# A change to a kernel

A Trainium2 kernel in Tile. Each change is traced through the code before it is run; then its result is given, and at the end why.

## The inputs

The reference program's inputs, by name, type and shape:

~~~text
x: float32 [32, 128, 128]
ctx_2048: float32 [32, 128, 256]
itok_Bx1_68_817: int32 [32, 1]
g_xattn: float32 [1]
g_ffn: float32 [1]
L0_xattn_b: float32 [128]
L0_ffn_wi: float32 [512, 128]
L0_ffn_bi: float32 [512]
L0_ffn_wo: float32 [128, 512]
L0_ffn_bo: float32 [128]
L0_ffn_lora_A: float32 [8, 16, 128]
L0_ffn_lora_B: float32 [8, 512, 16]
L0_ffn_gate_w: float32 [8, 128]
L0_ffn_gate_b: float32 [8]
~~~

## The kernel

This version passes the check below. Lines that stand in the diff are not repeated here, as marked.

~~~python
from contextlib import ExitStack
import concourse.bass as bass
import concourse.tile as tile
from concourse import mybir
from concourse._compat import with_exitstack
from concourse.masks import make_identity
FP = mybir.dt.float32
I32 = mybir.dt.int32
AF = mybir.ActivationFunctionType
ALU = mybir.AluOpType
AX = mybir.AxisListType
# ... lines 12 to 19 stand in the diff
NFC = DFF // P
EPS = 1e-5
MASK_VALUE = -1.0e12
FP_MIN = 2.0**-126
@with_exitstack
def gated_cross_block_kernel(
    ctx: ExitStack,
    tc: tile.TileContext,
    x: bass.AP,
    ctx_kv: bass.AP,
    seq_len: bass.AP,
    g_xattn: bass.AP,
    g_ffn: bass.AP,
    b_row: bass.AP,
    b_col: bass.AP,
    wi_t: bass.AP,
    bi_c: bass.AP,
    wo_t: bass.AP,
    bo: bass.AP,
    a_t: bass.AP,
    b_t: bass.AP,
    gate_t: bass.AP,
    gate_b: bass.AP,
    out: bass.AP,
# ... lines 44 to 56 stand in the diff
    def load(g):
# ... lines 58 to 106 stand in the diff
    wo_sb = const.tile([P, NFC, D], FP, name="wo_sb")
    nc.scalar.dma_start(out=wo_sb, in_=wo_t.rearrange("(c p) d -> p c d", p=P))
    a_sb = const.tile([P, E * R], FP, name="a_sb")
    nc.scalar.dma_start(out=a_sb, in_=a_t)
    bt_sb = const.tile([P, DFF], FP, name="bt_sb")
    nc.scalar.dma_start(out=bt_sb, in_=b_t)
    gw_sb = const.tile([P, E], FP, name="gw_sb")
    nc.scalar.dma_start(out=gw_sb, in_=gate_t)
    gb_rep = const.tile([P, E], FP, name="gb_rep")
    nc.scalar.dma_start(out=gb_rep, in_=gate_b.to_broadcast([P, E]))
    bi_sb = const.tile([P, NFC], FP, name="bi_sb")
# ... lines 118 to 408 stand in the diff
    import concourse.tile as _tile
    from concourse import mybir as _mybir
    from concourse.bass_utils import run_bass_kernel_spmd as _run
    a = {k: _np.asarray(v) for k, v in inputs.items()}
    ins = {
        "x": a["x"],
        "ctx": a["ctx_2048"],
        "seq_len": a["itok_Bx1_68_817"].reshape(1, B),
        "g_xattn": a["g_xattn"].reshape(1, 1),
        "g_ffn": a["g_ffn"].reshape(1, 1),
        "b_row": a["L0_xattn_b"].reshape(1, S),
        "b_col": a["L0_xattn_b"].reshape(S, 1),
        "wi_t": a["L0_ffn_wi"].T,
        "bi_c": a["L0_ffn_bi"].reshape(NFC, P).T,
        "wo_t": a["L0_ffn_wo"].T,
        "bo": a["L0_ffn_bo"].reshape(1, D),
        "a_t": a["L0_ffn_lora_A"].reshape(E * R, D).T,
        "b_t": a["L0_ffn_lora_B"].transpose(0, 2, 1).reshape(E * R, DFF),
        "gate_t": a["L0_ffn_gate_w"].T,
        "gate_b": a["L0_ffn_gate_b"].reshape(1, E),
    }
    nc = _bacc.Bacc("TRN2", target_bir_lowering=False, num_devices=1)
    arrays, args = {}, []
    for name, v in ins.items():
        v = _np.ascontiguousarray(v)
        arrays[f"in_{name}_dram"] = v
        args.append(nc.dram_tensor(f"in_{name}_dram", v.shape, _mybir.dt.from_np(v.dtype), kind="ExternalInput").ap())
    args.append(nc.dram_tensor("out_0_dram", (B, S, D), FP, kind="ExternalOutput").ap())
    with _tile.TileContext(nc) as tc:
        gated_cross_block_kernel(tc, *args)
    r = _run(nc, [arrays], core_ids=[0])
    return r.results[0]["out_0_dram"]
~~~

## The check

Each version is built for the chip and then run in the instruction-level simulator with its race detector on. The run must end, and the outputs must be finite and agree with the reference within bounds. A version can fail by a data race, a semaphore race, a deadlock, NaN or inf, wrong values, a read of memory that it has not written, or a refusal by the build. The simulator fills memory that was never written with NaN and refuses most reads of bytes that still belong to an earlier tile. Tile gives a tile its slot at its first write; tiles of one tag take their slots in the order in which the code first writes them, while other ready work may be reordered; a deadlock over slots is found when the kernel is built.

## Change 1, to the kernel above

~~~diff
--- before.py
+++ after.py
@@ -12,8 +12,10 @@
 P = 128
 B, S, D = 32, 128, 128
 H, DH = 16, 8
-HB = 4
-NG = H // HB
+HS = 16
+NS = 4
+HB = 2
+HH = NS * HB
 GB = 4
 NGRP = B // GB
 E, R, DFF = 8, 16, 512
@@ -44,13 +46,17 @@
 ):
     nc = tc.nc
     const = ctx.enter_context(tc.tile_pool(name="const", bufs=1))
-    xin = ctx.enter_context(tc.tile_pool(name="xin", bufs=3))
-    grp = ctx.enter_context(tc.tile_pool(name="grp", bufs=2))
+    xin = ctx.enter_context(tc.tile_pool(name="xin", bufs=5))
+    kin = ctx.enter_context(tc.tile_pool(name="kin", bufs=4))
+    grp = ctx.enter_context(tc.tile_pool(name="grp", bufs=3))
     bat = ctx.enter_context(tc.tile_pool(name="bat", bufs=3))
     ep = ctx.enter_context(tc.tile_pool(name="ep", bufs=3))
-    ffp = ctx.enter_context(tc.tile_pool(name="ffp", bufs=3))
-    ps_big = ctx.enter_context(tc.tile_pool(name="ps_big", bufs=2, space=bass.MemoryType.PSUM))
-    ps_sm = ctx.enter_context(tc.tile_pool(name="ps_sm", bufs=4, space=bass.MemoryType.PSUM))
+    ffp = ctx.enter_context(tc.tile_pool(name="ffp", bufs=2))
+    ps_lg = ctx.enter_context(tc.tile_pool(name="ps_lg", bufs=1, space=bass.MemoryType.PSUM))
+    ps_lt = ctx.enter_context(tc.tile_pool(name="ps_lt", bufs=1, space=bass.MemoryType.PSUM))
+    ps_av = ctx.enter_context(tc.tile_pool(name="ps_av", bufs=1, space=bass.MemoryType.PSUM))
+    ps_sm = ctx.enter_context(tc.tile_pool(name="ps_sm", bufs=3, space=bass.MemoryType.PSUM))
+    ctx.enter_context(tc.manual_schedule())
     def small(shape, name):
         return ps_sm.tile(shape, FP, tag="sm", name=name)
     loaded = {}
@@ -58,49 +64,67 @@
         bs = slice(g * GB, (g + 1) * GB)
         xg = xin.tile([P, GB, D], FP, tag="xg", name=f"xg{g}")
         nc.sync.dma_start(out=xg, in_=x[bs].rearrange("b s d -> s b d"))
-        cg = xin.tile([P, GB, 2 * D], FP, tag="cg", name=f"cg{g}")
-        nc.sync.dma_start(out=cg, in_=ctx_kv[bs].rearrange("b s d -> s b d"))
-        loaded[g] = (xg, cg)
+        kg = kin.tile([P, GB, D], FP, tag="kg", name=f"kg{g}")
+        nc.sync.dma_start(out=kg, in_=ctx_kv[bs, :, 0:D].rearrange("b s d -> s b d"))
+        vg = kin.tile([P, GB, D], FP, tag="vg", name=f"vg{g}")
+        nc.sync.dma_start(out=vg, in_=ctx_kv[bs, :, D : 2 * D].rearrange("b s d -> s b d"))
+        loaded[g] = (xg, kg, vg)
     load(0)
-    ident = const.tile([P, P], FP, name="ident")
-    make_identity(nc, ident)
-    ones = const.tile([P, P], FP, name="ones")
-    nc.vector.memset(ones, 1.0)
-    nhalf = const.tile([P, GB], FP, name="nhalf")
-    nc.vector.memset(nhalf, -0.5)
-    kidx = const.tile([P, S], FP, name="kidx")
-    nc.gpsimd.iota(kidx, [[1, S]], base=0, channel_multiplier=0, allow_small_or_imprecise_dtypes=True)
-    pidx_i = const.tile([P, 1], I32, name="pidx_i")
-    nc.gpsimd.iota(pidx_i, [[1, 1]], base=0, channel_multiplier=1)
-    strip_i = const.tile([P, 2], I32, name="strip_i")
-    nc.vector.tensor_scalar(strip_i[:, 0:1], pidx_i, 31, None, ALU.bitwise_and)
-    nc.vector.tensor_scalar(strip_i[:, 1:2], strip_i[:, 0:1], 3, None, ALU.logical_shift_right)
-    strip = const.tile([P, 2], FP, name="strip")
-    nc.vector.tensor_copy(strip, strip_i)
-    pidx = const.tile([P, 1], FP, name="pidx")
-    nc.vector.tensor_copy(pidx, pidx_i)
-    head_mask = const.tile([P, HB], FP, name="head_mask")
-    nc.vector.tensor_scalar(head_mask, kidx[:, 0:HB], strip[:, 1:2], None, ALU.is_equal)
-    row_mask = const.tile([P, HB], FP, name="row_mask")
-    nc.vector.tensor_scalar(row_mask, kidx[:, 0:HB], strip[:, 0:1], None, ALU.is_equal)
-    rev = const.tile([P, E], FP, name="rev")
-    nc.vector.tensor_scalar(rev, kidx[:, 0:E], -1.0, float(E), ALU.mult, ALU.add)
     len_i = const.tile([P, B], I32, name="len_i")
     nc.scalar.dma_start(out=len_i, in_=seq_len.to_broadcast([P, B]))
-    b_rep = const.tile([P, S], FP, name="b_rep")
-    nc.scalar.dma_start(out=b_rep, in_=b_row.to_broadcast([P, S]))
     b_key = const.tile([P, 1], FP, name="b_key")
     nc.scalar.dma_start(out=b_key, in_=b_col)
     gates = const.tile([P, 2], FP, name="gates")
     nc.scalar.dma_start(out=gates[:, 0:1], in_=g_xattn.to_broadcast([P, 1]))
     nc.scalar.dma_start(out=gates[:, 1:2], in_=g_ffn.to_broadcast([P, 1]))
+    ident = const.tile([P, P], FP, name="ident")
+    make_identity(nc, ident)
+    nhalf = const.tile([P, GB], FP, name="nhalf")
+    nc.vector.memset(nhalf, -0.5)
+    kidx = const.tile([P, E], FP, name="kidx")
+    nc.gpsimd.iota(kidx, [[1, E]], base=0, channel_multiplier=0, allow_small_or_imprecise_dtypes=True)
+    pidx_i = const.tile([P, 1], I32, name="pidx_i")
+    nc.gpsimd.iota(pidx_i, [[1, 1]], base=0, channel_multiplier=1)
+    row_i = const.tile([P, 1], I32, name="row_i")
+    nc.vector.tensor_scalar(row_i, pidx_i, 31, None, ALU.bitwise_and)
+    row = const.tile([P, 1], FP, name="row")
+    nc.vector.tensor_copy(row, row_i)
+    pidx = const.tile([P, 1], FP, name="pidx")
+    nc.vector.tensor_copy(pidx, pidx_i)
+    head_mask = const.tile([P, HB], FP, name="head_mask")
+    nc.vector.tensor_scalar(head_mask[:, 0:1], row, float(HS), None, ALU.is_lt)
+    nc.vector.tensor_scalar(head_mask[:, 1:2], row, float(HS), None, ALU.is_ge)
+    rev = const.tile([P, E], FP, name="rev")
+    nc.vector.tensor_scalar(rev, kidx, -1.0, float(E), ALU.mult, ALU.add)
+    qpads, kpads, values = [], [], []
+    for i in range(2):
+        t = const.tile([P, GB, H, HS], FP, name=f"kpad{i}")
+        nc.gpsimd.memset(t, 0.0)
+        nc.gpsimd.memset(t.rearrange("p b h c -> p (b h) c")[:, :, DH], 1.0)
+        kpads.append(t)
+        t = const.tile([P, GB, H, HS], FP, name=f"qpad{i}")
+        nc.vector.memset(t, 0.0)
+        nc.vector.memset(t.rearrange("p b h c -> p (b h) c")[:, :, DH + 1], 1.0)
+        qpads.append(t)
+    for i in range(2):
+        t = const.tile([P, GB, H, 32], FP, name=f"values{i}")
+        nc.gpsimd.memset(t, 0.0)
+        for odd in range(2):
+            at = odd * (DH + 1) + DH
+            nc.gpsimd.memset(
+                t.rearrange("p b (h o) e -> p (b h) o e", o=2)[:, :, odd, at : at + 1], 1.0
+            )
+        values.append(t)
     tg = const.tile([P, 2], FP, name="tg")
     nc.scalar.activation(tg, gates, AF.Tanh)
     len_f = const.tile([P, B], FP, name="len_f")
     nc.vector.tensor_copy(len_f, len_i)
+    some = const.tile([P, B], FP, name="some")
+    nc.vector.tensor_scalar(some, len_f, 0.0, None, ALU.is_gt)
     bias_key = const.tile([P, B], FP, name="bias_key")
     nc.vector.tensor_scalar(bias_key, len_f, pidx, MASK_VALUE, ALU.is_le, ALU.mult)
     nc.vector.tensor_scalar(bias_key, bias_key, b_key, None, ALU.add)
+    nc.vector.tensor_tensor(bias_key, bias_key, some, ALU.mult)
     load(1)
     wi_sb = const.tile([P, DFF], FP, name="wi_sb")
     nc.scalar.dma_start(out=wi_sb, in_=wi_t)
@@ -118,291 +142,370 @@
     nc.scalar.dma_start(out=bi_sb, in_=bi_c)
     bo2 = const.tile([P, D], FP, name="bo2")
     nc.scalar.dma_start(out=bo2, in_=bo.to_broadcast([P, D]))
-    nc.vector.tensor_scalar(bo2, bo2, 2.0, None, ALU.mult)
-    nmax = []
-    for i in range(2):
-        t = const.tile([P, P], FP, name=f"nmax{i}")
-        nc.vector.memset(t, 0.0)
-        nmax.append(t)
-    values = []
-    for i in range(2):
-        t = const.tile([P, GB, H, 32], FP, name=f"values{i}")
-        nc.gpsimd.memset(t, 0.0)
-        nc.gpsimd.memset(t.rearrange("p b h e -> p (b h) e")[:, :, DH : DH + 1], 1.0)
-        values.append(t)
-    def inv_std(mv, times, name):
+    load(2)
+    def scale_and_shift(mv, times, flag, name):
         ve = grp.tile([P, GB], FP, tag="ve", name=f"ve_{name}")
         nc.gpsimd.tensor_scalar(ve, mv[:, :, 1], EPS, times, ALU.add, ALU.mult)
+        nm = grp.tile([P, GB], FP, tag="nm", name=f"nm_{name}")
+        nc.gpsimd.tensor_scalar(nm, mv[:, :, 0], -1.0, 1.0, ALU.mult, ALU.mult)
         rs = grp.tile([P, GB], FP, tag="rs_" + name[:2], name=f"rs_{name}")
         nc.gpsimd.tensor_tensor(rs, ve, nhalf, ALU.pow)
-        return rs
+        if flag is not None:
+            nc.gpsimd.tensor_tensor(rs, rs, flag, ALU.mult)
+        sh = grp.tile([P, GB], FP, tag="sh_" + name[:2], name=f"sh_{name}")
+        nc.gpsimd.tensor_tensor(sh, nm, rs, ALU.mult)
+        return rs, sh
     def moments(src, mv, i, name):
         st = bat.tile([P, 6], FP, tag="st", name=f"st_{name}")
         nc.vector.bn_stats(st, src)
         nc.vector.bn_aggr(mv[:, i, :], st)
     group = {}
-    def begin(g):
-        xg, cg = loaded[g]
-        mv = grp.tile([P, GB, 2], FP, tag="mv1", name=f"mv1_{g}")
-        for i in range(GB):
-            moments(xg[:, i, :], mv, i, f"a{g}_{i}")
-        rs = inv_std(mv, float(DH), f"q_{g}")
-        v1 = values[g % 2]
+    batch = {}
+    def query_moments(n):
+        g, i = divmod(n, GB)
+        if i == 0:
+            xg, kg, vg = loaded[g]
+            mv = grp.tile([P, GB, 2], FP, tag="mv1", name=f"mv1_{g}")
+            group[g] = dict(xg=xg, kg=kg, vg=vg, mv=mv, q=qpads[g % 2], k=kpads[g % 2], v=values[g % 2])
+        moments(group[g]["xg"][:, i, :], group[g]["mv"], i, f"a{n}")
+    def group_keys(g):
+        G = group[g]
+        G["rs"], G["sh"] = scale_and_shift(
+            G["mv"], float(DH), some[:, g * GB : (g + 1) * GB], f"q_{g}"
+        )
         nc.gpsimd.tensor_copy(
-            v1[:, :, :, 0:DH], cg[:, :, D : 2 * D].rearrange("p b (h e) -> p b h e", e=DH)
-        )
-        bm = grp.tile([P, GB, S], FP, tag="bm", name=f"bm_{g}")
-        nc.vector.tensor_tensor(
-            bm,
-            len_f[:, g * GB : (g + 1) * GB].unsqueeze(2).to_broadcast([P, GB, S]),
-            kidx.unsqueeze(1).to_broadcast([P, GB, S]),
-            ALU.is_le,
-        )
-        nc.vector.scalar_tensor_tensor(
-            bm, bm, MASK_VALUE, b_rep.unsqueeze(1).to_broadcast([P, GB, S]), ALU.mult, ALU.add
-        )
+            G["k"].rearrange("p b h c -> p (b h) c")[:, :, 0:DH],
+            G["kg"].rearrange("p b (h e) -> p (b h) e", e=DH),
+        )
+        nc.gpsimd.tensor_copy(
+            G["k"][:, :, :, DH + 1],
+            bias_key[:, g * GB : (g + 1) * GB].unsqueeze(2).to_broadcast([P, GB, H]),
+        )
+        nc.gpsimd.memset(G["q"].rearrange("p b h c -> p (b h) c")[:, :, DH], 0.0)
+    def group_values(g):
+        G = group[g]
+        v = G["v"].rearrange("p b (h o) e -> p (b h) (o e)", o=2)
+        step = 32 + DH + 1
+        for odd in range(2):
+            nc.gpsimd.tensor_scalar(
+                v[:, :, odd * step : odd * step + DH],
+                G["vg"].rearrange("p b (h o e) -> p (b h) o e", o=2, e=DH)[:, :, odd, :],
+                tg[:, 0:1], 1.0, ALU.mult, ALU.mult,
+            )
         x1 = grp.tile([P, GB, D], FP, tag="x1", name=f"x1_{g}")
         mv2 = grp.tile([P, GB, 2], FP, tag="mv2", name=f"mv2_{g}")
-        group[g] = dict(xg=xg, cg=cg, mv=mv, rs=rs, v1=v1, bm=bm, x1=x1, mv2=mv2)
-    batch = {}
-    def prepare(n):
-        g, i = divmod(n, GB)
-        G = group[g]
-        qn = bat.tile([P, D], FP, tag="qn", name=f"qn{n}")
-        nc.vector.tensor_scalar(
-            qn, G["xg"][:, i, :], G["mv"][:, i, 0:1], G["rs"][:, i : i + 1], ALU.subtract, ALU.mult
-        )
-        pt = small([P, 2, P], f"pt{n}")
-        nc.tensor.transpose(pt[:, 0, :], qn, ident)
-        nc.tensor.transpose(pt[:, 1, :], G["cg"][:, i, 0:D], ident)
-        qk = bat.tile([P, 2, P], FP, tag="qk", name=f"qk{n}")
-        nc.scalar.copy(qk, pt)
-        sp = bat.tile([P, 2, HB, P], FP, tag="sp", name=f"sp{n}")
-        nc.gpsimd.tensor_tensor(
-            sp,
-            qk.unsqueeze(2).to_broadcast([P, 2, HB, P]),
+        G.update(x1=x1, mv2=mv2)
+    def normalise(n):
+        g, i = divmod(n, GB)
+        G = group[g]
+        nc.scalar.activation(
+            G["q"][:, i, :, 0:DH], G["xg"][:, i, :].rearrange("p (h e) -> p h e", e=DH),
+            AF.Identity, scale=G["rs"][:, i : i + 1], bias=G["sh"][:, i : i + 1],
+        )
+    def half_of(t, i, c):
+        return t[:, i, c * HH : (c + 1) * HH, :].rearrange("p h c -> p (h c)")
+    def spread(engine, dst, src):
+        engine.tensor_tensor(
+            dst,
+            src.unsqueeze(2).to_broadcast([P, 2, HB, P]),
             head_mask.unsqueeze(1).unsqueeze(3).to_broadcast([P, 2, HB, P]),
             ALU.mult,
         )
-        batch[n] = dict(qk=qk, sp=sp)
-    def maxima(n):
-        g, i = divmod(n, GB)
-        bm, T = group[g]["bm"], batch[n]
-        nm = nmax[n % 2]
-        nm4 = nm.rearrange("p (g r) -> p g r", r=32)
-        for half in range(2):
-            lg = ps_big.tile([P, 2, HB, S], FP, tag="big", name=f"lg{n}_{half}")
-            for s in range(2):
-                r0 = 32 * (2 * half + s)
+    def turn(n):
+        g, i = divmod(n, GB)
+        G = group[g]
+        pt = small([P, 4, P], f"pt{n}")
+        for s, t in enumerate((G["k"], G["q"])):
+            for c in range(2):
+                nc.tensor.transpose(pt[:, 2 * s + c, :], half_of(t, i, c), ident)
+        kq = bat.tile([P, 4, P], FP, tag="kq", name=f"kq{n}", bufs=5)
+        nc.scalar.copy(kq, pt)
+        ks = bat.tile([P, 2, HB, P], FP, tag="ks", name=f"ks{n}")
+        spread(nc.gpsimd, ks, kq[:, 0:2, :])
+        batch[n] = dict(kq=kq, ks=ks)
+    def logits(n, half):
+        T = batch[n]
+        lg = ps_lg.tile([P, NS, HB, S], FP, tag="lg", name=f"lg{n}_{half}")
+        T["lg", half] = lg
+        return [
+            lambda r=slice(32 * s, 32 * s + 32), s=s: nc.tensor.matmul(
+                lg[:, s], lhsT=T["kq"][r, 2 + half, :], rhs=T["ks"][r, half], start=True, stop=True
+            )
+            for s in range(NS)
+        ]
+    def maxima(n, half):
+        g, i = divmod(n, GB)
+        lg = batch[n].pop(("lg", half))
+        nc.vector.tensor_reduce(
+            group[g]["q"][:, i, half * HH : (half + 1) * HH, DH],
+            lg.rearrange("p s j k -> p (s j) k"), AX.X, ALU.max, negate=True,
+        )
+    def turn_again(n):
+        g, i = divmod(n, GB)
+        pq = small([P, 2, P], f"pq{n}")
+        for c in range(2):
+            nc.tensor.transpose(pq[:, c, :], half_of(group[g]["q"], i, c), ident)
+        qs = bat.tile([P, 2, HB, P], FP, tag="qs", name=f"qs{n}")
+        spread(nc.vector, qs, pq)
+        batch[n]["qs"] = qs
+    def weights(n, half):
+        T = batch[n]
+        lt = ps_lt.tile([P, NS, HB, P], FP, tag="lt", name=f"lt{n}_{half}")
+        T["lt", half] = lt
+        return [
+            lambda r=slice(32 * s, 32 * s + 32), s=s: nc.tensor.matmul(
+                lt[:, s], lhsT=T["kq"][r, half, :], rhs=T["qs"][r, half], start=True, stop=True
+            )
+            for s in range(NS)
+        ]
+    def together(first, second):
+        for a, b in ((0, 1), (2, 3), (1, 0), (3, 2)):
+            if first:
+                first[a]()
+            if second:
+                second[b]()
+    def exponentials(n, half):
+        lt = batch[n].pop(("lt", half))
+        e = ep.tile([P, HH, P], FP, tag="e", name=f"e{n}_{half}")
+        nc.scalar.activation(e, lt.rearrange("p s j q -> p (s j) q"), AF.Exp)
+        batch[n]["e", half] = e
+    def attend(n, half):
+        g, i = divmod(n, GB)
+        T = batch[n]
+        if "av" not in T:
+            T["av"] = ps_av.tile([P, 2, P], FP, tag="av", name=f"av{n}")
+        e = T.pop(("e", half))
+        for odd in range(2):
+            for j in range(HH // 2):
+                h = 2 * j + odd
                 nc.tensor.matmul(
-                    lg[:, s], lhsT=T["qk"][r0 : r0 + 32, 0, :], rhs=T["sp"][r0 : r0 + 32, 1],
-                    start=True, stop=True,
+                    T["av"][32 * j : 32 * j + 32, half, :],
+                    lhsT=group[g]["v"][:, i, HH * half + h, :], rhs=e[:, h, :],
+                    start=(odd == 0), stop=(odd == 1),
                 )
-            lb = bat.tile([P, 2 * HB, S], FP, tag="lb", name=f"lb{n}_{half}")
-            nc.vector.tensor_tensor(
-                lb, lg.rearrange("p s j k -> p (s j) k"),
-                bm[:, i, :].unsqueeze(1).to_broadcast([P, 2 * HB, S]), ALU.add,
+    def attended(n):
+        T = batch[n]
+        avs = bat.tile([P, 2, P], FP, tag="avs", name=f"avs{n}")
+        nc.scalar.copy(avs, T.pop("av"))
+        T["avs"] = avs
+    def residual(n):
+        g, i = divmod(n, GB)
+        G, T = group[g], batch.pop(n)
+        avt = small([P, 4, P], f"avt{n}")
+        for c in range(2):
+            nc.tensor.transpose(avt[:, c, :], T["avs"][:, c, :], ident)
+        av = avt[:, 0:2, :].rearrange("p c (j e) -> p (c j) e", e=32)[:, :, 0 : 2 * DH + 2]
+        av = av.rearrange("p h (o e) -> p h o e", o=2)
+        rd = bat.tile([P, H // 2, 2], FP, tag="rd", name=f"rd{n}")
+        nc.vector.reciprocal(rd, av[:, :, :, DH])
+        at = avt[:, 2, :]
+        nc.vector.tensor_tensor(
+            at.rearrange("p (h o e) -> p h o e", o=2, e=DH),
+            av[:, :, :, 0:DH], rd.unsqueeze(3).to_broadcast([P, H // 2, 2, DH]), ALU.mult,
+        )
+        nc.vector.tensor_tensor(G["x1"][:, i, :], at, G["xg"][:, i, :], ALU.add)
+        moments(G["x1"][:, i, :], G["mv2"], i, f"b{n}")
+    def ffn_tokens(g):
+        G = group[g]
+        rs2, sh2 = scale_and_shift(G["mv2"], 1.0, None, f"f_{g}")
+        x2 = ffp.tile([P, GB, D], FP, tag="x2", name=f"x2_{g}")
+        for i in range(GB):
+            nc.scalar.activation(
+                x2[:, i, :], G["x1"][:, i, :], AF.Identity,
+                scale=rs2[:, i : i + 1], bias=sh2[:, i : i + 1],
             )
-            nc.vector.tensor_reduce(
-                nm4[:, 2 * half : 2 * half + 2, 0:HB],
-                lb.rearrange("p (s j) k -> p s j k", j=HB), AX.X, ALU.max, negate=True,
-            )
-    def spread_maxima(n):
-        T = batch[n]
-        pm = small([P, P], f"pm{n}")
-        nc.tensor.transpose(pm, nmax[n % 2], ident)
-        mt = bat.tile([P, HB, P], FP, tag="mt", name=f"mt{n}")
-        nc.vector.tensor_tensor(
-            mt,
-            pm.unsqueeze(1).to_broadcast([P, HB, P]),
-            row_mask.unsqueeze(2).to_broadcast([P, HB, P]),
-            ALU.mult,
-        )
-        T["mt"] = mt
-    def attend(n):
-        g, i = divmod(n, GB)
-        G, T = group[g], batch.pop(n)
-        av = small([P, NG, P], f"av{n}")
-        for half in range(2):
-            lt = ps_big.tile([P, 2, HB, P], FP, tag="big", name=f"lt{n}_{half}")
-            for s in range(2):
-                r0 = 32 * (2 * half + s)
-                nc.tensor.matmul(
-                    lt[:, s], lhsT=T["qk"][r0 : r0 + 32, 1, :], rhs=T["sp"][r0 : r0 + 32, 0],
-                    start=True, stop=False,
-                )
-            for s in range(2):
-                r0 = 32 * (2 * half + s)
-                nc.tensor.matmul(
-                    lt[:, s], lhsT=ones[r0 : r0 + HB, :], rhs=T["mt"][r0 : r0 + HB],
-                    start=False, stop=True,
-                )
-            e = ep.tile([P, 2 * HB, P], FP, tag="e", name=f"e{n}_{half}")
-            nc.scalar.activation(
-                e, lt.rearrange("p s j q -> p (s j) q"), AF.Exp, bias=bias_key[:, n : n + 1]
-            )
-            for h in range(2 * HB):
-                j, s = h % HB, 2 * half + h // HB
-                nc.tensor.matmul(
-                    av[32 * j : 32 * j + 32, s, :],
-                    lhsT=G["v1"][:, i, 2 * HB * half + h, :], rhs=e[:, h, :],
-                    start=True, stop=True,
-                )
-        avs = bat.tile([P, NG, P], FP, tag="avs", name=f"avs{n}")
-        nc.scalar.copy(avs, av)
-        avt = small([P, NG, P], f"avt{n}")
-        for s in range(NG):
-            nc.tensor.transpose(avt[:, s, :], avs[:, s, :], ident)
-        avh = avt.rearrange("p g (j e) -> p (g j) e", e=32)
-        rd = bat.tile([P, H], FP, tag="rd", name=f"rd{n}")
-        nc.vector.reciprocal(rd, avh[:, :, DH])
-        at = bat.tile([P, H, DH], FP, tag="at", name=f"at{n}")
-        nc.vector.tensor_tensor(
-            at, avh[:, :, 0:DH], rd.unsqueeze(2).to_broadcast([P, H, DH]), ALU.mult
-        )
-        nc.vector.scalar_tensor_tensor(
-            G["x1"][:, i, :], at.rearrange("p h e -> p (h e)"), tg[:, 0:1], G["xg"][:, i, :],
-            ALU.mult, ALU.add,
-        )
-        moments(G["x1"][:, i, :], G["mv2"], i, f"b{n}")
-    def ffn_route(g):
-        G = group[g]
-        rs2 = inv_std(G["mv2"], 1.0, f"f_{g}")
+        G["x2"] = x2
+    def ffn_turn(g):
+        G = group[g]
         px = small([P, GB, P], f"px{g}")
         for i in range(GB):
-            x2 = bat.tile([P, D], FP, tag="x2", name=f"x2_{g}_{i}")
-            nc.vector.tensor_scalar(
-                x2, G["x1"][:, i, :], G["mv2"][:, i, 0:1], rs2[:, i : i + 1], ALU.subtract, ALU.mult
-            )
-            nc.tensor.transpose(px[:, i, :], x2, ident)
+            nc.tensor.transpose(px[:, i, :], G["x2"][:, i, :], ident)
         xt = ffp.tile([P, GB, P], FP, tag="xt", name=f"xt{g}")
         nc.scalar.copy(xt, px)
+        G["xt"] = xt
+    def ffn_project(g):
+        G = group[g]
+        xt = G["xt"]
         pg = small([P, GB, E], f"pg{g}")
+        for i in range(GB):
+            nc.tensor.matmul(pg[:, i, :], lhsT=xt[:, i, :], rhs=gw_sb, start=True, stop=True)
+        sc = grp.tile([P, GB, E], FP, tag="sc", name=f"sc_{g}")
+        nc.vector.tensor_tensor(sc, pg, gb_rep.unsqueeze(1).to_broadcast([P, GB, E]), ALU.add)
         pz = small([P, GB, E * R], f"pz{g}")
         for i in range(GB):
-            nc.tensor.matmul(pg[:, i, :], lhsT=xt[:, i, :], rhs=gw_sb, start=True, stop=True)
-        for i in range(GB):
             nc.tensor.matmul(pz[:, i, :], lhsT=xt[:, i, :], rhs=a_sb, start=True, stop=True)
-        def over_e(t):
-            return t.unsqueeze(2).to_broadcast([P, GB, E])
-        def row(t):
-            return t.unsqueeze(1).to_broadcast([P, GB, E])
-        def wide(tag):
-            return grp.tile([P, GB, E], FP, tag=tag, name=f"{tag}_{g}")
-        def thin(tag):
-            return grp.tile([P, GB], FP, tag=tag, name=f"{tag}_{g}")
-        sc = wide("sc")
-        nc.vector.tensor_tensor(sc, pg, row(gb_rep), ALU.add)
-        mx = thin("mx")
+        z = ffp.tile([P, GB, E * R], FP, tag="z", name=f"z{g}")
+        nc.scalar.copy(z, pz)
+        G.update(sc=sc, z=z)
+    def over_e(t):
+        return t.unsqueeze(2).to_broadcast([P, GB, E])
+    def wide(tag, g):
+        return grp.tile([P, GB, E], FP, tag=tag, name=f"{tag}_{g}")
+    def thin(tag, g):
+        return grp.tile([P, GB], FP, tag=tag, name=f"{tag}_{g}")
+    def ffn_scores(g):
+        sc = group[g]["sc"]
+        mx = thin("mx", g)
         nc.vector.tensor_reduce(mx, sc, AX.X, ALU.max)
         nc.vector.tensor_tensor(sc, sc, over_e(mx), ALU.subtract)
         nc.scalar.activation(sc, sc, AF.Exp)
-        sm = thin("sm")
-        nc.vector.tensor_reduce(sm, sc, AX.X, ALU.add)
-        nc.vector.reciprocal(sm, sm)
-        nc.vector.tensor_tensor(sc, sc, over_e(sm), ALU.mult)
-        nc.vector.scalar_tensor_tensor(sc, sc, FP_MIN, sc, ALU.is_ge, ALU.mult)
-        def first_best(k):
-            v, c, hot = thin(f"v{k}"), thin(f"c{k}"), wide(f"hot{k}")
-            nc.vector.tensor_reduce(v, sc, AX.X, ALU.max)
-            nc.vector.tensor_tensor(hot, sc, over_e(v), ALU.is_equal)
-            nc.vector.tensor_tensor(hot, hot, row(rev), ALU.mult)
-            nc.vector.tensor_reduce(c, hot, AX.X, ALU.max)
-            nc.vector.tensor_tensor(hot, hot, over_e(c), ALU.is_equal)
-            return v, hot
-        va, hot_a = first_best(0)
-        nc.vector.scalar_tensor_tensor(sc, hot_a, -2.0, sc, ALU.mult, ALU.add)
-        vb, hot_b = first_best(1)
-        w = thin("w")
-        nc.vector.tensor_tensor(w, va, vb, ALU.add)
-        nc.vector.tensor_scalar(w, w, tg[:, 1:2], None, ALU.mult)
-        zts = []
-        for k, hot in ((0, hot_a), (1, hot_b)):
-            zm = ffp.tile([P, GB, E * R], FP, tag="zm", name=f"zm{g}_{k}")
-            nc.vector.tensor_tensor(
-                zm.rearrange("p b (e r) -> p (b e) r", r=R),
-                pz.rearrange("p b (e r) -> p (b e) r", r=R),
-                hot.rearrange("p b e -> p (b e)").unsqueeze(2).to_broadcast([P, GB * E, R]),
-                ALU.mult,
-            )
-            zts.append(zm)
-        G.update(xt=xt, w=w, zm=zts)
-    def ffn_turn(g):
-        G = group[g]
-        zt = []
-        for k in range(2):
-            pzt = small([P, GB, P], f"pzt{g}_{k}")
-            for i in range(GB):
-                nc.tensor.transpose(pzt[:, i, :], G["zm"][k][:, i, :], ident)
-            t = ffp.tile([P, GB, P], FP, tag="zt", name=f"zt{g}_{k}")
-            nc.scalar.copy(t, pzt)
-            zt.append(t)
-        G["zt"] = zt
-        G["h"] = grp.tile([P, NFC, GB * P], FP, tag="h", name=f"h{g}")
-    def ffn_hidden(g, chunks):
-        G = group[g]
-        xt = G["xt"].rearrange("p b t -> p (b t)")
-        for c in chunks:
-            cs = slice(c * P, (c + 1) * P)
-            hs = []
-            for k in range(2):
-                ph = small([P, GB * P], f"ph{g}_{c}_{k}")
-                nc.tensor.matmul(ph, lhsT=wi_sb[:, cs], rhs=xt, start=True, stop=False)
-                nc.tensor.matmul(
-                    ph, lhsT=bt_sb[:, cs], rhs=G["zt"][k].rearrange("p b t -> p (b t)"),
-                    start=False, stop=True,
-                )
-                r = ffp.tile([P, GB * P], FP, tag="r", name=f"r{g}_{c}_{k}", bufs=4)
-                nc.scalar.activation(r, ph, AF.Relu, bias=bi_sb[:, c : c + 1])
-                hs.append(r)
-            nc.gpsimd.tensor_tensor(G["h"][:, c, :], hs[0], hs[1], ALU.add)
-    def ffn_out(g):
-        G = group.pop(g)
-        po = small([P, GB, D], f"po{g}")
+    def ffn_choice(g, k):
+        G = group[g]
+        sc = G["sc"]
+        if k == 0:
+            sm = thin("sm", g)
+            nc.vector.tensor_reduce(sm, sc, AX.X, ALU.add)
+            nc.vector.reciprocal(sm, sm)
+            nc.vector.tensor_tensor(sc, sc, over_e(sm), ALU.mult)
+            nc.vector.scalar_tensor_tensor(sc, sc, FP_MIN, sc, ALU.is_ge, ALU.mult)
+        v, c, hot = thin(f"v{k}", g), thin(f"c{k}", g), wide(f"hot{k}", g)
+        nc.vector.tensor_reduce(v, sc, AX.X, ALU.max)
+        nc.vector.tensor_tensor(hot, sc, over_e(v), ALU.is_equal)
+        nc.vector.tensor_tensor(hot, hot, rev.unsqueeze(1).to_broadcast([P, GB, E]), ALU.mult)
+        nc.vector.tensor_reduce(c, hot, AX.X, ALU.max)
+        nc.vector.tensor_tensor(hot, hot, over_e(c), ALU.is_equal)
+        G[f"v{k}"], G[f"hot{k}"] = v, hot
+        if k == 0:
+            nc.vector.scalar_tensor_tensor(sc, hot, -2.0, sc, ALU.mult, ALU.add)
+            masked(g, 0)
+        else:
+            nc.vector.tensor_tensor(hot, hot, G["hot0"], ALU.subtract)
+            masked(g, 1)
+            w = thin("w", g)
+            nc.vector.tensor_tensor(w, G["v0"], v, ALU.add)
+            nc.vector.tensor_scalar(w, w, tg[:, 1:2], None, ALU.mult)
+            G["w"] = w
+    def masked(g, k):
+        G = group[g]
+        zm = ffp.tile([P, GB, E * R], FP, tag=f"zm{k}", name=f"zm{g}_{k}")
+        nc.gpsimd.tensor_tensor(
+            zm.rearrange("p b (e r) -> p (b e) r", r=R),
+            G["z"].rearrange("p b (e r) -> p (b e) r", r=R),
+            G[f"hot{k}"].rearrange("p b e -> p (b e)").unsqueeze(2).to_broadcast([P, GB * E, R]),
+            ALU.mult,
+        )
+        G["zm", k] = zm
+    def ffn_features(g, k):
+        G = group[g]
+        pzt = small([P, GB, P], f"pzt{g}_{k}")
         for i in range(GB):
+            nc.tensor.transpose(pzt[:, i, :], G["zm", k][:, i, :], ident)
+        zt = ffp.tile([P, GB, P], FP, tag=f"zt{k}", name=f"zt{g}_{k}")
+        nc.scalar.copy(zt, pzt)
+        G["zt", k] = zt
+        if k == 0:
+            G["h"] = ffp.tile([P, NFC, GB * P], FP, tag="h", name=f"h{g}")
+    def ffn_first(g, c):
+        G = group[g]
+        cs = slice(c * P, (c + 1) * P)
+        ph = small([P, GB * P], f"ph{g}_{c}")
+        nc.tensor.matmul(
+            ph, lhsT=wi_sb[:, cs], rhs=G["xt"].rearrange("p b t -> p (b t)"), start=True, stop=False
+        )
+        nc.tensor.matmul(
+            ph, lhsT=bt_sb[:, cs], rhs=G["zt", 0].rearrange("p b t -> p (b t)"),
+            start=False, stop=True,
+        )
+        r = ffp.tile([P, GB * P], FP, tag="r0", name=f"r{g}_{c}_0", bufs=3)
+        nc.scalar.activation(r, ph, AF.Relu, bias=bi_sb[:, c : c + 1])
+        G["ph", c], G["r", c] = ph, r
+    def ffn_second(g, c):
+        G = group[g]
+        cs = slice(c * P, (c + 1) * P)
+        ph = G.pop(("ph", c))
+        nc.tensor.matmul(
+            ph, lhsT=bt_sb[:, cs], rhs=G["zt", 1].rearrange("p b t -> p (b t)"),
+            start=False, stop=True, skip_group_check=True,
+        )
+        r = ffp.tile([P, GB * P], FP, tag="r1", name=f"r{g}_{c}_1", bufs=3)
+        nc.scalar.activation(r, ph, AF.Relu, bias=bi_sb[:, c : c + 1])
+        nc.gpsimd.tensor_tensor(G["h"][:, c, :], G.pop(("r", c)), r, ALU.add)
+    def ffn_out(g, part):
+        G = group[g]
+        nb = GB // 2
+        po = small([P, nb, D], f"po{g}_{part}")
+        if part == 0:
+            G["y"] = ffp.tile([P, GB, D], FP, tag="y", name=f"y{g}")
+        y = G["y"]
+        for k in range(nb):
+            i = part * nb + k
             for c in range(NFC):
                 nc.tensor.matmul(
-                    po[:, i, :], lhsT=G["h"][:, c, i * P : (i + 1) * P], rhs=wo_sb[:, c, :],
+                    po[:, k, :], lhsT=G["h"][:, c, i * P : (i + 1) * P], rhs=wo_sb[:, c, :],
                     start=(c == 0), stop=(c == NFC - 1),
                 )
-        y = ffp.tile([P, GB, D], FP, tag="y", name=f"y{g}")
-        nc.vector.tensor_tensor(y, po, bo2.unsqueeze(1).to_broadcast([P, GB, D]), ALU.add)
-        for i in range(GB):
+        nc.vector.tensor_tensor(po, po, bo2.unsqueeze(1).to_broadcast([P, nb, D]), ALU.add)
+        for k in range(nb):
+            i = part * nb + k
             nc.vector.scalar_tensor_tensor(
-                y[:, i, :], y[:, i, :], G["w"][:, i : i + 1], G["x1"][:, i, :], ALU.mult, ALU.add
+                y[:, i, :], po[:, k, :], G["w"][:, i : i + 1], G["x1"][:, i, :], ALU.mult, ALU.add
             )
-        nc.sync.dma_start(
-            out=out[g * GB : (g + 1) * GB].rearrange("b s d -> s b d"), in_=y
-        )
-    def ffn_steps(g):
-        return [
-            [lambda: ffn_route(g)],
-            [lambda: ffn_turn(g), lambda: ffn_hidden(g, [0])],
-            [lambda: ffn_hidden(g, [1]), lambda: ffn_hidden(g, [2])],
-            [lambda: ffn_hidden(g, [3]), lambda: ffn_out(g)],
-        ]
-    begin(0)
-    prepare(0)
-    maxima(0)
-    prepare(1)
-    for n in range(B):
-        g, i = divmod(n, GB)
-        if i == 0 and g + 2 < NGRP:
-            load(g + 2)
-        spread_maxima(n)
-        if n + 1 < B:
-            maxima(n + 1)
-        if g > 0:
-            for step in ffn_steps(g - 1)[i]:
-                step()
-        attend(n)
-        if i == 1 and g + 1 < NGRP:
-            begin(g + 1)
-        if n + 2 < B:
-            prepare(n + 2)
-    for steps in ffn_steps(NGRP - 1):
-        for step in steps:
-            step()
+        if part == 1:
+            nc.sync.dma_start(out=out[g * GB : (g + 1) * GB].rearrange("b s d -> s b d"), in_=y)
+            del group[g]
+    ffn_plan = {
+        (0, 0): [(2, lambda g: ffn_second(g, 0)), (2, lambda g: ffn_first(g, 1))],
+        (0, 1): [
+            (2, lambda g: ffn_second(g, 1)), (2, lambda g: ffn_first(g, 2)),
+            (1, ffn_tokens), (1, ffn_turn),
+        ],
+        (1, 0): [(1, ffn_project), (2, lambda g: ffn_second(g, 2))],
+        (1, 1): [(1, ffn_scores), (2, lambda g: ffn_first(g, 3))],
+        (2, 0): [(1, lambda g: ffn_choice(g, 0)), (2, lambda g: ffn_second(g, 3))],
+        (2, 1): [(1, lambda g: ffn_choice(g, 1)), (2, lambda g: ffn_out(g, 0))],
+        (3, 0): [(2, lambda g: ffn_out(g, 1)), (1, lambda g: ffn_features(g, 0)), (1, lambda g: ffn_features(g, 1))],
+        (3, 1): [(1, lambda g: ffn_first(g, 0))],
+    }
+    def ffn(t, half):
+        G, r = divmod(t, GB)
+        for back, step in ffn_plan[r, half]:
+            if 0 <= G - back < NGRP:
+                step(G - back)
+    def inside(n):
+        return 0 <= n < B
+    nc.vector.tensor_scalar(bo2, bo2, 2.0, None, ALU.mult)
+    for i in range(GB):
+        query_moments(i)
+    group_keys(0)
+    for t in range(-GB, B + 2 * GB):
+        g, r = divmod(t, GB)
+        if r == 0 and 3 <= g + 3 < NGRP:
+            load(g + 3)
+        together(
+            logits(t + 2, 0) if inside(t + 2) else None, weights(t, 1) if inside(t) else None
+        )
+        if inside(t):
+            exponentials(t, 1)
+        if inside(t + 2):
+            maxima(t + 2, 0)
+        if inside(t - 1):
+            attend(t - 1, 0)
+            attended(t - 1)
+        if inside(t + 4):
+            normalise(t + 4)
+        if inside(t + 3):
+            turn(t + 3)
+        if inside(t + 2 * GB):
+            query_moments(t + 2 * GB)
+        ffn(t, 0)
+        if inside(t + 1):
+            turn_again(t + 1)
+        if r == 1 and g + 1 < NGRP:
+            group_values(g + 1)
+        together(
+            logits(t + 2, 1) if inside(t + 2) else None, weights(t, 0) if inside(t) else None
+        )
+        if inside(t):
+            exponentials(t, 0)
+        if inside(t + 2):
+            maxima(t + 2, 1)
+        if inside(t - 1):
+            residual(t - 1)
+        ffn(t, 1)
+        if inside(t):
+            attend(t, 1)
+        if r == 3 and 0 < g + 2 < NGRP:
+            group_keys(g + 2)
 def kernel(**inputs):
     import numpy as _np
     import concourse.bacc as _bacc
~~~

### Trace

1. Hunks, in order.
- Constants: HS=16, NS=4, HB=2, HH=8; NG removed.
- Pools: `xin` 5, `kin` 4, `grp` 3, `ffp` 2; PSUM `ps_lg`, `ps_lt`, `ps_av` at 1, `ps_sm` at 3; `tc.manual_schedule()`.
- `load` splits `cg` into `kg`, `vg`; new constants `qpads`, `kpads`, `values`, `some`; `head_mask` rebuilt.
- Attention and FFN are cut into stages, driven by `for t in range(-GB, B + 2 * GB)`; the four row-tiled strip matmuls now write one tile of `lg` or `lt`.

2. PSUM total. `lg` is [P,4,2,128] fp32: 4096 B, 2 banks. `lt` is the same, 2 banks. `av` is 1024 B, padded to 1 bank. The largest `sm` tile is 2048 B, 3 banks for three slots. Sum 2+2+1+3 = 8 of 8 banks, which fits exactly.

3. Do row tiles collide in a bank? `lg[:, s]` is 1024 B: s=0,1 lie in the first bank, s=2,3 in the second. Each is written on all 128 partitions by a matmul with `lhsT=T["kq"][r, 2 + half, :]`, `r=slice(32*s, 32*s+32)`, so each s is a different row tile. Before the change, `lg[:, s]` was [4,128], a whole bank per row tile. The Trainium skill, "PSUM — Partial Sum Buffer", states that different row tiles cannot access one bank at the same time, that software must synchronise them, and that doing otherwise raises the collision error or gives wrong sums. Tile gives two TensorE instructions queue order only.

4. `together` with both lists issues: lg0 (rows 0, lg bank A), lt1 (rows 32, lt bank A), lg2 (rows 64, lg B), lt3 (rows 96, lt B), then lg1 (rows 32, lg A), lt0, lg3, lt2. The first four use four row tiles and four banks. lg1 follows lt1 on row tile 32, so it streams after lt1. The Trainium skill, "TensorE: Matmul & The Clock Gate", states that matmuls start and end in program order; lt1 ending implies lg0 has ended. That gives a timing argument for the middle trips only, with no semaphore between lg0 and lg1.

5. First and last trips. At t=-2, `inside(t)` is false, so `second` is None. The order is `first[0]`, `first[2]`, `first[1]`, `first[3]`: lg0 (rows 0, bank A), lg2 (rows 64, bank B), lg1 (rows 32, bank A), lg3 (rows 96, bank B). No two share a row tile, so all four may be in flight; the same page measures such tiles starting about 4 ns apart. lg0 and lg1 write bank A on all quadrants with nothing ordering them but the queue. The same holds at t=-1, and at t=30, 31 for `lt` (order 1,3,0,2). The suspicion stays open and leads to a bank conflict at t=-2. `tc.manual_schedule()` is not described anywhere in the printed code; no printed line adds a wait.

6. Does `start=True` harm the neighbour in the bank? lg1 clears bits, not data, and nothing accumulates there. In `attend`, each j writes its own quadrant `32*j`, odd=0 starts and odd=1 adds; the other half's columns are complete or not yet begun. No value is lost.

7. Slots of `sm`, bufs 3, with `ph` held across stages. Allocation order at t=4, in half 1 of t=7, at t=8 and at the start of t=9:
- t=4: pt7, (ffn g=-1 skipped), pq5, avt3, px0. All are short-lived.
- t=7 half 1: avt6, ph0_0 (held).
- t=8: pt11; `ffn_second(0,0)` frees ph0_0; ph0_1 held; pq9, avt7; `ffn_second(0,1)` frees; ph0_2 held; px1.
- t=9: pt12, pg1, pz1, with ph0_2 held until `ffn_second(0,2)` after them. pt12 is freed by the `kq` copy, pg1 by `sc`, both earlier in program order.
At most one tile is held long, leaving two rotating slots. Allocation is from a free pool; even in strict rotation ph0_2, px1, pt12 would make pg1 need ph0_2's slot, a possible deadlock only if slots rotate rigidly, which the printed lines do not say.

8. `ps_av` bufs 1. `attend(t,1)` ends trip t and opens av_t; `attend(t,0)` and `attended(t)` in trip t+1 free it before `attend(t+1,1)`. `lt{t}_1` is read by `exponentials(t,1)` before `lt{t}_0` is written; `lg` likewise by `maxima`. Tag `e`, bufs 3: e_t_1 freed at the end of t, e_t_0 in t+1; at most 2 to 3 live. No cycle.

9. SBUF lifetimes. `kq` n is made at t=n-3, last read at t=n: 4 live, bufs 5. `xg` g is loaded at t=4(g-3), last read at t=4g+4, after load(g+4) at the head of that trip: 5 live, bufs 5. `vg` g is read at t=4g-3, `kg` at 4g-5. `x1` g is first written at t=4g+1, last read at 4g+11; x1 g+3 is written at 4g+13, inside bufs 3. `h` g lives 4g+8 to 4g+11. `xt` g lives 4g+4 to 4g+9, xt g+2 at 4g+12.

10. Shared pads. `group_keys(g+2)` at r=3: g+2=1 at t=-1, and group G at t=4G-5. It overwrites the pad of G-2, whose last batch 4G-5 had `turn_again` at t=4G-6. `normalise(4G)` follows at t=4G-4. `group[G]` exists from `query_moments(4G)` at t=4G-8; for G=1 that is t=-4. `group_values(G)` at t=4G-3 overwrites values of G-2, last read by `attend(4G-5,0)` at t=4G-4. All orders hold.

11. Values. Column 8: k holds 1, q holds 0, then -max. Column 9: k holds the bias, q holds 1. Columns 10..15 are memset to 0. Strip s holds heads 2s, 2s+1, split by `head_mask` at row 16, matching `(s j)`. `step` = 41 puts the odd head at its columns 9..16 with the one at 17, the even head at 0..7 with the one at 8; `residual` reads 18 columns as 2×9. `ph` accumulates B·z·(hot1-hot0) on set bits, since the ScalarE read leaves them alone and other `sm` tiles use other banks. Lengths run 68 to 817 by the input's name, so `some` is 1.

12. Legality. GpSimd operands (`kq`, `z`, `hot`, pads) are all SBUF. `spread(nc.vector, qs, pq)`, the `at` product and the `po` add each take one PSUM input. `avt[:, 2, :]` is written by VectorE before its read; slot 3 is never touched. `po` has one group per k, finished before the next start.

13. Weighing. Values, lifetimes and space close. The open fault is step 5: two row tiles writing one bank × quadrant with queue order only, present in the instruction stream on every schedule from t=-2. The permutation in `together` separates them in steady state at best and collapses in the first and last two trips. The slot concern of step 7 is only possible and depends on allocation order. The forecast is a PSUM bank conflict between lg0 and lg1, reported as a data race.

Verdict before the run: it fails with a data race (chance of passing: 36 in 100).

### Result

The version failed with a data race.

~~~text
PsumBankConflict: PSUM bank conflict (core 0): PE WRITE(lg0_0_231) and the earlier PE WRITE(lg0_0_231) both use PSUM bank 0, partitions 0-31, and nothing orders them: the earlier instruction is PE instruction #5 and engine PE is only synchronized with PE instructions through #4. PSUM collision: two Tensor Engine matmuls from different row tiles (stationary operands at SBUF partitions 0 and 32, tiling mode 32x128) write the same PSUM bank quadrant (partitions 0-127 and 0-127) without ordering. The PE array runs different row tiles of one tiling mode concurrently; on trn2 this is NRT error 1004 (PSUM_COLLISION) at 4 or more fp32 columns per matmul and silently wrong sums at 1-2 columns.
Prior Instruction I-232 :  PE Matmult wait:S[Pool_49]>=23 out=[dt.float32@lg0_0_231_set:[[1024, 128], [1, 256]]] in=[dt.float32@ks0_222_set:[[512, 32], [1, 256]], dt.float32@kq0_220_set+256:[[512, 32], [1, 128]]] start_tensor_calc=True stop_tensor_calc=True tile_size=(32, 128) tile_position=(0, 0) 
Current Instruction I-234 :  PE Matmult out=[dt.float32@lg0_0_231_set+256:[[1024, 128], [1, 256]]] in=[dt.float32@ks0_222_set+16384:[[512, 32], [1, 256]], dt.float32@kq0_220_set+16640:[[512, 32], [1, 128]]] start_tensor_calc=True stop_tensor_calc=True tile_size=(32, 128) tile_position=(32, 0) 
~~~

## Trying a fix

Steps 3 and 5 of the trace found this fault. I-232 writes `lg0_0_231_set` from row tile (0, 0), and I-234 writes it at +256 from (32, 0). Both hit PSUM bank 0, with PE synchronised only through #4. A repair must give each bank one row tile; `lt` shares the slip.

~~~diff
--- before.py
+++ after.py
@@ -229,16 +229,20 @@
         T["lg", half] = lg
         return [
-            lambda r=slice(32 * s, 32 * s + 32), s=s: nc.tensor.matmul(
-                lg[:, s], lhsT=T["kq"][r, 2 + half, :], rhs=T["ks"][r, half], start=True, stop=True
-            )
-            for s in range(NS)
+            lambda r=slice(32 * s, 32 * s + 32), at=2 * (s % 2) + c, c=c: nc.tensor.matmul(
+                lg[:, at], lhsT=T["kq"][r, 2 + c, :], rhs=T["ks"][r, c], start=True, stop=True
+            )
+            for s in (2 * half, 2 * half + 1)
+            for c in range(2)
         ]
     def maxima(n, half):
         g, i = divmod(n, GB)
         lg = batch[n].pop(("lg", half))
-        nc.vector.tensor_reduce(
-            group[g]["q"][:, i, half * HH : (half + 1) * HH, DH],
-            lg.rearrange("p s j k -> p (s j) k"), AX.X, ALU.max, negate=True,
-        )
+        for c in range(2):
+            h = HH * c + 2 * HB * half
+            nc.vector.tensor_reduce(
+                group[g]["q"][:, i, h : h + 2 * HB, DH].rearrange("p (s j) -> p s j", j=HB),
+                lg.rearrange("p (s c) j k -> p s c j k", c=2)[:, :, c],
+                AX.X, ALU.max, negate=True,
+            )
     def turn_again(n):
         g, i = divmod(n, GB)
@@ -254,8 +258,9 @@
         T["lt", half] = lt
         return [
-            lambda r=slice(32 * s, 32 * s + 32), s=s: nc.tensor.matmul(
-                lt[:, s], lhsT=T["kq"][r, half, :], rhs=T["qs"][r, half], start=True, stop=True
-            )
-            for s in range(NS)
+            lambda r=slice(32 * s, 32 * s + 32), at=2 * (s % 2) + c, c=c: nc.tensor.matmul(
+                lt[:, at], lhsT=T["kq"][r, c, :], rhs=T["qs"][r, c], start=True, stop=True
+            )
+            for s in (2 * half, 2 * half + 1)
+            for c in range(2)
         ]
     def together(first, second):
@@ -276,12 +281,14 @@
             T["av"] = ps_av.tile([P, 2, P], FP, tag="av", name=f"av{n}")
         e = T.pop(("e", half))
-        for odd in range(2):
-            for j in range(HH // 2):
-                h = 2 * j + odd
-                nc.tensor.matmul(
-                    T["av"][32 * j : 32 * j + 32, half, :],
-                    lhsT=group[g]["v"][:, i, HH * half + h, :], rhs=e[:, h, :],
-                    start=(odd == 0), stop=(odd == 1),
-                )
+        for c in range(2):
+            for odd in range(2):
+                for s in range(2):
+                    j = 2 * half + s
+                    nc.tensor.matmul(
+                        T["av"][32 * j : 32 * j + 32, c, :],
+                        lhsT=group[g]["v"][:, i, HH * c + 2 * j + odd, :],
+                        rhs=e[:, 2 * HB * s + HB * c + odd, :],
+                        start=(odd == 0), stop=(odd == 1),
+                    )
     def attended(n):
         T = batch[n]
~~~

Each half now takes two strips and both column blocks, so slots 0,1 and slots 2,3 each come from one row tile. `maxima` and `attend` follow the new head order; in each `av` quadrant, block 0 closes before block 1 starts. PSUM stays at 8 banks. The risks are the split reduce pattern, a head mix-up, and the slot order of `sm` with a held `ph`, which the first fault may have hidden. Passing is likelier than not. Chance of passing: 77 in 100.

The patched version passed the check.

The run confirms that the bank conflict is gone, that the values agree and that the slots of `sm` hold; the patched version was not run on a chip. The patch cures the fault for `lg` and `lt`, though no run tested the `lt` hunk alone. It gives up the single reduction per half in `maxima`, now two. The cause's "must give each bank one row tile" is too strong: a wait between the two matmuls would also order them. Nor could the first fault have hidden a deadlock over the slots of `sm`: that is found at the build, which the failing version passed.

## Why change 1 failed

The deciding rule comes from the Trainium skill, "PSUM — Partial Sum Buffer": different row tiles may not use one bank at once, and software must order them. In the original kernel HB=4 made `lg[:, s]` 2048 B, a bank per row tile, and this protected the strips without a wait.

By that page a chip would be harmed too (not run): these matmuls write 256 columns, and the error was measured from 4.

The trace in hindsight. The deciding steps 3 and 5 hold: two row tiles per bank, and the pair lg0 and lg1 at t=-2.

Step 7's slot doubt is settled: a deadlock over slots is found when the kernel is built, and both the failing and the patched version were built and reached the simulator. Step 4's "so it streams after lt1" was a guess; the failing run stopped at its first trips, so whether the interleave orders the middle trips stays open. No run reached the `lt` conflict at t=30, 31; it follows from the same rule, and the patched version's layout removes it. Step 5 could not see inside `tc.manual_schedule()`; I-234 shows no wait. Step 11 took the length range from an input's name. Step 1 lists `values` among the new constants, but the kernel before the change already had it; the change moves it and places the ones of the odd heads in another column.

To carry over. When a change shrinks the output slice of row-tiled matmuls, compute each slice's bytes against the 2 KiB bank and check that no bank × quadrant is written from two row tiles without a wait. Trace the first and last trips too, where an interleaved partner list is empty.
